# A change to a kernel

A Trainium2 kernel in raw Bass. Each change is traced through the code before it is run; then its result is given, and at the end why.

## The inputs

From the reference program:

~~~python
kernel_name = 'mk_xattn_seq_d1_seqx_r2_0bd140'
~~~

The reference program's inputs, by name, type and shape:

~~~text
x: float32 [16, 512, 512]
ctx_1024: float32 [16, 512, 512]
mask_BxSxS2_ik1: int32 [16, 512, 512]
L0_xattn_Wq: float32 [512, 512]
L0_xattn_bq: float32 [512]
L0_xattn_Wk: float32 [512, 512]
L0_xattn_bk: float32 [512]
L0_xattn_Wv: float32 [512, 512]
L0_xattn_bv: float32 [512]
L0_xattn_Wo: float32 [512, 512]
L0_xattn_bo: float32 [512]
L0_xattn_ln_g: float32 [512]
L0_xattn_ln_b: float32 [512]
~~~

## The kernel

This version passes the check below. Parts that the changes do not touch are left out, as marked.

~~~python
from contextlib import ExitStack
import concourse.bass as bass
from concourse import mybir
FP32 = mybir.dt.float32
FP32R = mybir.dt.float32r
BF16 = mybir.dt.bfloat16
INT32 = mybir.dt.int32
ALU = mybir.AluOpType
ACT = mybir.ActivationFunctionType
AX = mybir.AxisListType
NB = 16
L = 512
H = 512
P = 128
NH = 16
D = H // NH
HG = P // D
NG = NH // HG
NC = L // P
NK = H // P
EPS = 1e-5
SCALE = float(D) ** -0.5
MASKED = float(2 ** 60)
ROOT = float(2 ** 30)
LOWEST = -3.0e38
FULL = 16
UPS = NG * NC
UNITS = NB * UPS
GROUPS = NB * NG
LOOK = 6
START = -15
END = UNITS + 2
LAST = GROUPS - 1
SS, PS, CS, VS, WS = 3, 3, 4, 4, 2
MADE = 2 * NG
AWAKE = {-12: 9, -10: 4, -9: 4, -8: 4, -7: 4, -6: 4}
KEPT = 4
STACKED = 3 * FULL
ROWS_IN = 2 * FULL
class Plan:
    SLOT = {0: ("V", 0, 3), 1: ("O", -1, 0), 2: ("O", -1, 1), 3: ("O", -1, 2), 4: ("O", -1, 3),
            5: ("K", 1, 0), 6: ("Q", 1, 0), 7: ("Q", 1, 1), 8: ("K", 1, 1), 9: ("K", 1, 2),
            10: ("Q", 1, 2), 11: ("Q", 1, 3), 12: ("K", 1, 3), 13: ("V", 1, 0),
            14: ("V", 1, 1), 15: ("V", 1, 2)}
    FIRST_CASTS = {-15: ((0, 0), (0, 1)), -14: ((0, 2), (0, 3)), -13: ((1, 0), (1, 1)),
                   -12: ((1, 2), (1, 3))}
    CASTS = {14: ((1, 0),), 15: ((1, 1),), 0: ((1, 2), (1, 3)), 3: ((0, 0), (0, 1)),
             4: ((0, 2), (0, 3))}
    SPLITS = {1: ((1, 0), (1, 1), (1, 2), (1, 3)), 4: ((0, 0), (0, 1)), 5: ((0, 2), (0, 3))}
    BY_VECTOR = (8, 9, 10)
    MASKS = {13: 0, 14: 1, 15: 2, 1: 3}
    MAKE = {-7: ("K", 0, 2), -6: ("Q", 0, 2), -5: ("Q", 0, 3), -4: ("K", 0, 3)}
    LOADED = (4, 4, 8, 5)
    BIASED = (None, None, 6, 3)
    INVERSE, NORMED, SCALED = (3, 3, 3, 4), (4, 4, 4, 8), (7, 7, 6, 9)
    def __init__(self):
        self.at, self.no, self.qk, self.v, self.o, self.unit = {}, {}, {}, {}, {}, {}
        self.qk_list = []
        for y in range(START, END):
            kind, seq, n = self.SLOT[y % UPS]
            seq += y // UPS
            if not 0 <= seq < NB or y >= UNITS:
                continue
            tile = (kind, seq, n)
            self.at[y], self.unit[tile] = tile, y
            self.no[tile] = len(self.no)
            if kind in "QK":
                self.qk[tile] = len(self.qk_list)
                self.qk_list.append(tile)
            else:
                kinds = self.v if kind == "V" else self.o
                kinds[tile] = len(kinds)
        self.second_bank = [tile for tile, n in self.no.items() if n % 2 and n < 10]
        for n in range(NC):
            self.o["O", NB - 1, n] = NC * (NB - 1) + n
        self.ring = {}
        for y in range(START, END):
            for item in (self.score(y, 0), self.score(y, 1), self.score(y, 2), self.score(y, 3),
                         self.mask(y), self.sums(y)):
                if item:
                    self.ring[item] = len(self.ring)
    def score(self, y, h):
        a = y + LOOK
        return ("A", a // NC, a % NC, h) if 0 <= a < UNITS else None
    def sums(self, y):
        g, k = divmod(y - 4, NC)
        return ("S", g) if k == 0 and 0 <= g < GROUPS else None
    def stack_group(self, y):
        g, k = divmod(y + 8, NC)
        return g if k == 0 and 0 <= g < GROUPS else None
    def mask(self, y):
        s, kc = (y + 3) // UPS, self.MASKS.get(y % UPS)
        return ("M", s, kc) if kc is not None and 0 <= s < NB else None
    def casts(self, y, when):
        if y in self.FIRST_CASTS:
            return [(0, use, t) for use, t in self.FIRST_CASTS[y]]
        seq = y // UPS + (2 if y % UPS > 8 else 1)
        return [(seq, use, t) for use, t in when.get(y % UPS, ())] if 0 < seq < NB else []
    def by_vector(self, tile):
        y = self.unit[tile]
        return y > 0 and y % UPS in self.BY_VECTOR
    def rows_ahead(self, y, leads):
        return [self.at[y + lead] for n, lead in enumerate(leads)
                if lead and self.at.get(y + lead, "-")[0] == "O" and self.at[y + lead][2] == n]
    def rows_due(self, y, lags):
        return [self.at[y - lag] for n, lag in enumerate(lags)
                if self.at.get(y - lag, "-")[0] == "O" and self.at[y - lag][2] == n]
    def max_group(self, y):
        g, k = divmod(y + 2, NC)
        return g if k == 0 and 0 <= g < GROUPS else None
    def tile(self, y):
        return self.at.get(y)
    def before(self, tile):
        same = [y for t, y in self.unit.items() if y < self.unit[tile]
                and (t in self.second_bank) == (tile in self.second_bank)]
        return self.at[max(same)] if same else None
PLAN = Plan()
def cast_no(seq, use, t):
    return 2 * NK * seq + NK * (1 - use if seq else use) + t
def xattn_program(nc, x, xT, cT, mask, WqT, WkT, WvT, WoT, bq, bk, bv, bo, ln_g, ln_b, out):
    w_scratch = nc.dram_tensor("w_scratch", (2 * NG, P, 2, NK, P), FP32, kind="Internal").ap()
    stack_scratch = nc.dram_tensor("stack_scratch", (2, KEPT, 2, P, L), FP32, kind="Internal").ap()
    max_scratch = nc.dram_tensor("max_scratch", (2, HG, 2, HG, NC, D), FP32, kind="Internal").ap()
    with ExitStack() as ctx:
        def sb(name, shape, dt=FP32):
            return ctx.enter_context(nc.sbuf_tensor(name, shape, dt))
        def banks(name, n):
            return ctx.enter_context(nc.psum_tensor(name, [P, n, L], FP32))
        with ExitStack() as landed:
            def land(name, shape):
                return landed.enter_context(nc.sbuf_tensor(name, shape, FP32))
            c_raw, x_raw = land("c_raw", [P, NK, L]), land("x_raw", [P, NK, L])
            wo_raw = land("wo_raw", [P, NK, H])
            mask_raw = land("mask_raw", [P, CS, L]), land("mask_raw2", [P, CS, L])
            bv_all = land("bv_all", [P, NG, P])
        c_lo, x_lo = sb("c_lo", [P, NK, L], FP32R), sb("x_lo", [P, NK, L], FP32R)
        wo_lo = sb("wo_lo", [P, NK, H], FP32R)
# ... lines 138 to 155 left out
        bo_all = sb("bo_all", [P, H])
# ... lines 157 to 171 left out
        proj_bank = banks("proj_bank", 1)
        def sem(name):
            return ctx.enter_context(nc.semaphore(name))
# ... lines 175 to 182 left out
        bv_wide = sem("bv_wide")
        bv_wo = sem("bv_wo")
        bo_ready = sem("bo_ready")
# ... lines 186 to 193 left out
        hi_out, lo_out, v_out, o_out = sem("hi_out"), sem("lo_out"), sem("v_out"), sem("o_out")
# ... lines 195 to 201 left out
        halves_kept, minus_ones = sem("halves_kept"), sem("minus_ones")
# ... lines 203 to 217 left out
        def landing(use, t):
            if use < 2:
                return (c_raw, x_raw)[use][:, t]
            return mask_raw[t % 2][:, 2 + t // 2].bitcast(INT32)
        wk_raw = probs[:, 0].rearrange("p t (n c) -> p t n c", n=NG)
        wq_raw = probs[:, 1].rearrange("p t (n c) -> p t n c", n=NG)
        def by_tile(t):
            return t.rearrange("p n (t c) -> p t n c", t=NK).bitcast(FP32R)
        def make_weights(eng, ops, tile):
            i = PLAN.qk[tile]
            src = (wq_raw if tile[0] == "Q" else wk_raw)[:, :, tile[2]]
            if i >= WS:
                eng.wait_ge(proj_done, PLAN.no[PLAN.qk_list[i - WS]] + 1)
            if i:
                eng.wait_ge(first_lo, i)
            ops.tensor_copy(w_tile[:, i % WS, 0], src).then_inc(first_hi, 1)
            eng.wait_ge(first_hi, i + 1)
            ops.tensor_tensor(w_tile[:, i % WS, 1], src, w_tile[:, i % WS, 0].bitcast(FP32),
                              ALU.subtract).then_inc(first_lo, 1)
        def last_bank(n):
            other = 1 - PLAN.ring["S", LAST] % 2
            return (proj_bank[:, 0], ring[:, other], exp_banks[:, 2], exp_banks[:, 3])[n]
        def bank(tile):
            return (ctx_bank if tile in PLAN.second_bank else proj_bank)[:, 0]
        block = ctx.enter_context(nc.Block())
        @block.sync
        def _(sp):
            def load_weight(w, dst, done):
                sp.dma_start(dst, w.rearrange("(t p) n -> p t n", p=P)).then_inc(done, FULL)
            def load_input(seq, use, tiles=range(NC)):
                if use == 0 and seq:
                    sp.wait_ge(proj_done, PLAN.no["V", seq - 1, NC - 1] + 1)
                elif use == 1 and seq:
                    sp.wait_ge(proj_done, PLAN.no["Q", seq - 1, NG - 1] + 1)
                elif seq >= 2:
                    sp.wait_ge(proj_done, PLAN.no["O", seq - 2, NC - 1] + 1)
                elif seq:
                    sp.wait_ge(wk_scratch, 2 * FULL)
                for t in tiles:
                    sp.dma_start(landing(use, t),
                                 (cT, xT, mask)[use][seq, t * P:(t + 1) * P, :]).then_inc(
                                     in_loaded[use][t], FULL)
            def scratch(w, parts, split, done):
                sp.wait_ge(split, 2)
                for part in range(2):
                    sp.dma_start(w_scratch[w * NG:(w + 1) * NG, :, part].rearrange("n p t c -> p n (t c)"),
                                 parts[part]).then_inc(done, FULL)
            def load_weights(tile):
                i = PLAN.qk[tile]
                if i < MADE:
                    return
                sp.wait_ge(proj_done, PLAN.no[PLAN.qk_list[i - WS]] + 1)
                sp.wait_ge(wk_scratch if tile[0] == "K" else wq_scratch, 2 * FULL)
                w = (0 if tile[0] == "K" else NG) + tile[2]
                sp.dma_start(w_tile[:, i % WS].bitcast(FP32), w_scratch[w]).then_inc(
                    w_loaded[i % WS], FULL)
            def load_row(tile):
                n = PLAN.o[tile]
                if n >= NC:
                    sp.wait_ge(rows_stored[n % NC], FULL * (n // NC))
                else:
                    sp.wait_ge(wq_scratch, 2 * FULL)
                sp.dma_start(rows[:, n % NC], x[tile[1], tile[2] * P:(tile[2] + 1) * P, :]).then_inc(
                    rows_loaded[n % NC], FULL)
            def store_row(tile):
                n = PLAN.o[tile]
                sp.wait_ge(row_done, n + 1)
                sp.dma_start(out[tile[1], tile[2] * P:(tile[2] + 1) * P, :], rows[:, n % NC]
                             ).then_inc(rows_stored[n % NC], FULL)
            load_weight(WkT, probs[:, 0], wk_loaded)
            load_input(0, 0)
            load_weight(WqT, probs[:, 1], wq_loaded)
            load_input(0, 1)
            for dst, src in ((bk_s, bk), (bq_s, bq)):
                sp.dma_start(dst[:, :], src).then_inc(qk_bias_loaded, FULL)
            load_weight(WvT, probs[:, 2], wv_loaded)
            load_input(0, 2)
            def keep_halves(tile):
                g, i = tile[1] * NG + tile[2], PLAN.qk[tile]
                done = (q_stacked if tile[0] == "Q" else k_stacked)
                if g >= KEPT:
                    sp.wait_ge(done[(g - KEPT) % SS], STACKED * ((g - KEPT) // SS + 1))
                kept = stack_scratch[0 if tile[0] == "Q" else 1, g % KEPT]
                sp.wait_ge(hi_out, i + 1)
                sp.dma_start(kept[0], qk_hi[:, :].bitcast(FP32)).then_inc(halves_kept, FULL)
                sp.wait_ge(lo_out, i + 1)
                sp.dma_start(kept[1], qk_lo[:, :].bitcast(FP32)).then_inc(halves_kept, FULL)
            def stack(kind, g):
                if g >= SS:
                    sp.wait_ge(scored, 2 * NC * (g - SS + 1))
                sp.wait_ge(halves_kept, 2 * FULL * (PLAN.qk[kind, g // NG, g % NG] + 1))
                dst, done = (q_stack, q_stacked) if kind == "Q" else (k_stack, k_stacked)
                kept = stack_scratch[0 if kind == "Q" else 1, g % KEPT]
                for part, src in enumerate((0, 1, 0) if kind == "Q" else (0, 0, 1)):
                    sp.dma_start(
                        dst[part * D:(part + 1) * D, g % SS * HG:(g % SS + 1) * HG, :].bitcast(FP32),
                        kept[src].rearrange("(h d) n -> d h n", d=D)).then_inc(done[g % SS], FULL)
            def store_maxes(g):
                sp.wait_ge(max_turned, g + 1)
                if g >= 2:
                    sp.wait_ge(max_loaded[(g - 2) % SS], ROWS_IN * ((g - 2) // SS + 1))
                if g >= SS:
                    sp.wait_ge(scored, 2 * NC * (g - SS + 1))
                sp.dma_start(max_scratch[g % 2].rearrange("b a h c i -> (b a h c) i"),
                             max_turns[:, :]).then_inc(max_stored, FULL)
            def load_maxes(g):
                sp.wait_ge(max_stored, FULL * (g + 1))
                for part in range(2):
                    row = q_stack[3 * D + part:3 * D + part + 1, g % SS * HG:(g % SS + 1) * HG, :]
                    sp.dma_start(
                        row.bitcast(FP32).rearrange("p h (c b i) -> p (h c) b i", c=NC, b=HG),
                        max_scratch[g % 2, :, part:part + 1].rearrange("b a h c i -> a (h c) b i")
                    ).then_inc(max_loaded[g % SS], FULL)
            for y in range(START, END):
                if PLAN.stack_group(y):
                    stack("Q", PLAN.stack_group(y))
                if PLAN.max_group(y) is not None:
                    store_maxes(PLAN.max_group(y))
                tile = PLAN.tile(y + 1)
                if tile and tile[0] in "QK":
                    load_weights(tile)
                tile = PLAN.tile(y - 1)
                if tile and tile[0] in "QK":
                    keep_halves(tile)
                    if PLAN.qk[tile] < 2:
                        stack(tile[0], 0)
                if PLAN.max_group(y) is not None:
                    load_maxes(PLAN.max_group(y))
                if PLAN.stack_group(y + 1):
                    stack("K", PLAN.stack_group(y + 1))
                if y == -1:
                    scratch(1, (total[:, :, :], rows[:, :, :]), wq_split, wq_scratch)
                if y == 0:
                    scratch(0, (ctx_hi[:, :].bitcast(FP32), ctx_lo[:, :].bitcast(FP32)), wk_split,
                            wk_scratch)
                for tile in PLAN.rows_ahead(y, PLAN.LOADED):
                    load_row(tile)
                seq, at = y // UPS + 1, y % UPS
                if at == 1 and 0 < seq < NB:
                    load_input(seq, 0)
                if at in range(6, 6 + NC) and 0 < seq < NB:
                    load_input(seq, 2, (at - 6,))
                if at == 13 and 0 <= seq < NB - 1:
                    load_input(seq + 1, 1)
                if y == 1:
                    load_weight(WoT, wo_raw[:, :, :], wo_loaded)
                    for dst, src in ((bv_s, bv), (bo_all, bo), (g_all, ln_g), (b_all, ln_b)):
                        sp.dma_start(dst[:, :], src).then_inc(consts_loaded, FULL)
                for tile in PLAN.rows_due(y - 1, PLAN.SCALED):
                    store_row(tile)
                if y == UNITS - 2:
                    for n in range(NC - 1):
                        load_row(("O", NB - 1, n))
            load_row(("O", NB - 1, NC - 1))
            for n in range(NC):
                store_row(("O", NB - 1, n))
            for n in range(NC):
                sp.wait_ge(rows_stored[n], FULL * NB)
        @block.gpsimd
        def _(pool):
            ident = total[:, 0, 0:P]
            nc.gpsimd.memset(ident, 0.0).then_inc(consts_made, 1)
            nc.gpsimd.memset(eps_t[:, :], EPS).then_inc(consts_made, 1)
            nc.gpsimd.memset(half_t[:, :], -0.5).then_inc(consts_made, 1)
            nc.gpsimd.memset(ones[:, :], 1.0).then_inc(consts_made, 1)
            nc.gpsimd.memset(masked_t[:, :], MASKED).then_inc(consts_made, 1)
            pool.wait_ge(consts_made, 5)
            nc.gpsimd.affine_select(out=ident, in_=ident, compare_op=ALU.not_equal,
                                    fill=1.0, base=0, pattern=[[-1, P]],
                                    channel_multiplier=1).then_inc(consts_made, 1)
            pool.wait_ge(consts_made, 6)
            nc.gpsimd.tensor_scalar(ident_bf[:, :], ident, -1.0, None,
                                    ALU.mult).then_inc(consts_made, 1)
            def split_lo(seq, use, t):
                hi, lo = ((c_hi, c_lo), (x_hi, x_lo))[use]
                pool.wait_ge(hi_split, cast_no(seq, use, t) + 1)
                nc.gpsimd.tensor_tensor(lo[:, t], landing(use, t), hi[:, t].bitcast(FP32),
                                        ALU.subtract).then_inc(lo_split, 1)
            def add_bias(tile):
                n = PLAN.o[tile]
                pool.wait_ge(bo_ready, 1)
                pool.wait_ge(rows_loaded[n % NC], FULL * (n // NC + 1))
                nc.gpsimd.tensor_tensor(rows[:, n % NC], rows[:, n % NC], bo_all[:, :],
                                        ALU.add).then_inc(row_biased, 1)
            def add_probs(g, k):
                u = g * NC + k
                pool.wait_ge(exps, 2 * u + 2)
                if k == 1:
                    if g >= 1:
                        pool.wait_ge(ring_filled, PLAN.ring["S", g - 1] + 1)
                    else:
                        pool.wait_ge(wq_scratch, 2 * FULL)
                    first = probs[:, (u - 1) % PS]
                else:
                    pool.wait_ge(adds, 4 * g + 1)
                    first = total[:, :, :]
                nc.gpsimd.tensor_tensor(total[:, :, :], first, probs[:, u % PS],
                                        ALU.add).then_inc(adds, 1)
            def add_half(g, wave):
                u = g * NC + 3
                heads = slice(2 - 2 * wave, 4 - 2 * wave)
                pool.wait_ge(exps, 2 * u + wave + 1)
                pool.wait_ge(adds, 4 * g + 2)
                nc.gpsimd.tensor_tensor(total[:, heads], total[:, heads], probs[:, u % PS, heads],
                                        ALU.add).then_inc(adds, 1)
            def split_max(g):
                pool.wait_ge(ring_free, PLAN.ring["A", g, NC - 1, HG - 1] + 1)
                if g >= 1:
                    pool.wait_ge(max_turned, g)
                nc.gpsimd.tensor_copy(max_parts[:, 0], maxes[:, g % 2]).then_inc(max_rounded, 1)
                pool.wait_ge(max_rounded, g + 1)
                nc.gpsimd.tensor_tensor(max_parts[:, 1], maxes[:, g % 2],
                                        max_parts[:, 0].bitcast(FP32),
                                        ALU.subtract).then_inc(max_split, 1)
            def inverse_deviation(tile):
# ... lines 433 to 437 left out
                nc.gpsimd.tensor_tensor(rstd[:, at], moments[:, n % NC, 1:2], eps_t[:, :],
                                        ALU.add).then_inc(eps_added, 1)
                pool.wait_ge(eps_added, n + 1)
                nc.gpsimd.tensor_tensor(rstd[:, at], rstd[:, at], half_t[:, :],
# ... lines 442 to 445 left out
            def scale_row(tile):
                n = PLAN.o[tile]
                pool.wait_ge(row_normed, n + 1)
                if n == 0:
                    pool.wait_ge(consts_loaded, 4 * FULL)
                nc.gpsimd.tensor_tensor(rows[:, n % NC], rows[:, n % NC], g_all[:, :],
                                        ALU.mult).then_inc(row_scaled, 1)
                pool.wait_ge(row_scaled, n + 1)
                nc.gpsimd.tensor_tensor(rows[:, n % NC], rows[:, n % NC], b_all[:, :],
                                        ALU.add).then_inc(row_done, 1)
            def low_weights(src, hi, lo, done):
                pool.wait_ge(done, 1)
                nc.gpsimd.tensor_tensor(lo, src, hi.bitcast(FP32), ALU.subtract).then_inc(done, 1)
            for y in range(START, END):
# ... lines 460 to 481 left out
                if y == 12:
                    pool.wait_ge(bv_wo, 1)
                    pool.wait_ge(wo_split, 1)
                    nc.gpsimd.tensor_tensor(wo_lo[:, :, :], wo_raw[:, :, :],
                                            wo_hi[:, :, :].bitcast(FP32),
                                            ALU.subtract).then_inc(wo_split, 1)
            for n in range(NC):
                m = PLAN.o["O", NB - 1, n]
                pool.wait_ge(bo_ready, 1)
                pool.wait_ge(rows_loaded[n], FULL * (m // NC + 1))
                nc.gpsimd.tensor_tensor(rows[:, n], rows[:, n], bo_all[:, :],
                                        ALU.add).then_inc(tail_biased, 1)
            for n in range(NC):
                inverse_deviation(("O", NB - 1, n))
        @block.scalar
        def _(act):
            def seed(u, wave):
                s, kc = u // UPS, u % NC
                if u % UPS < NC:
                    act.wait_ge(ring_free, PLAN.ring["M", s, kc] + 1)
                if u >= 1:
                    act.wait_ge(exps, 2 * u - 1 + wave)
                else:
                    act.wait_ge(banks_written, 1)
                nc.scalar.copy(exp_banks[:, 2 - 2 * wave:4 - 2 * wave, :],
                               biasT[:, kc:kc + 1, :].to_broadcast([P, 2, L])).then_inc(seeded, 1)
            def convert_mask(s, c):
                words = landing(2, c).bitcast(FP32)
                act.wait_ge(in_loaded[2][c], FULL * (s + 1))
                nc.scalar.activation(words, words.bitcast(INT32), ACT.Square,
                                     scale=ROOT).then_inc(mask_scaled, 1)
                act.wait_ge(mask_scaled, s * NC + c + 1)
                if s >= 1:
                    act.wait_ge(ring_free, PLAN.ring["A", s * NG - 1, c, HG - 1] + 1)
                    act.wait_ge(ring_filled, PLAN.ring["M", s - 1, NC - 1] + 1)
                nc.scalar.activation(bias[:, c], words, ACT.Relu, bias=masked_t[:, 0:1],
                                     scale=-1.0).then_inc(bias_ready, 1)
            def exp(u, wave):
# ... lines 520 to 523 left out
                if u >= PS and wave == 0:
                    g, kc = divmod(u - PS, NC)
                    act.wait_ge(ctx_mm, u - PS + (2 if g == LAST else 1))
                    if g == LAST:
                        pass
# ... lines 529 to 535 left out
            def evacuate(tile):
                kind, seq, n = tile
                act.wait_ge(proj_done, PLAN.no[tile] + 1)
                if kind == "V":
                    m = seq * NC + n
                    if m >= VS:
                        s, kc = divmod(m - VS, NC)
                        act.wait_ge(ctx_mm, s * UPS + 3 * NC + kc + 1)
                    nc.scalar.copy(v[:, m % VS], bank(tile)).then_inc(v_out, 1)
                else:
# ... lines 546 to 553 left out
            def normalise_row(tile):
                n = PLAN.o[tile]
                act.wait_ge(shift_ready, n + 1)
                nc.scalar.activation(rows[:, n % NC], rows[:, n % NC], ACT.Identity,
                                     bias=shift[:, n % NC:n % NC + 1],
                                     scale=rstd[:, n % NC:n % NC + 1]).then_inc(row_normed, 1)
            def cast(seq, use, t):
                act.wait_ge(in_loaded[use][t], FULL * (seq + 1))
                if seq:
                    act.wait_ge(proj_done, PLAN.no[("V", "Q")[use], seq - 1, NC - 1] + 1)
                nc.scalar.copy((c_hi, x_hi)[use][:, t], landing(use, t)).then_inc(hi_split, 1)
            act.wait_ge(consts_made, 5)
            nc.scalar.copy(warm[:, :], eps_t[:, :]).then_inc(table_loaded, 1)
            for y in range(START, END):
                for wave in range(2):
# ... lines 569 to 572 left out
                    tile = PLAN.tile(y - 1)
                    if wave == 0 and tile and tile[0] != "O" and not PLAN.by_vector(tile):
# ... lines 575 to 586 left out
                for c in PLAN.casts(y, PLAN.CASTS):
                    cast(*c)
                for tile in PLAN.rows_due(y, PLAN.NORMED):
                    normalise_row(tile)
                s, c = divmod(y + 8, UPS)
                if c < NC and 0 <= s < NB:
                    convert_mask(s, c)
            for n in range(NC):
                normalise_row(("O", NB - 1, n))
        @block.vector
        def _(dve):
            def split(src, hi, lo, done):
                nc.vector.tensor_copy(hi, src).then_inc(done, 1)
                dve.wait_ge(done, 1)
                nc.vector.tensor_tensor(lo, src, hi.bitcast(FP32), ALU.subtract).then_inc(done, 1)
            nc.vector.memset(k_stack[3 * D:3 * D + 2, :, :].bitcast(FP32),
                             -1.0).then_inc(minus_ones, 1)
            dve.wait_ge(wk_loaded, FULL)
            make_weights(dve, nc.vector, ("K", 0, 0))
            dve.wait_ge(wq_loaded, FULL)
            nc.vector.tensor_scalar(probs[:, 1], probs[:, 1], SCALE, None,
                                    ALU.mult).then_inc(wq_scaled, 1)
            dve.wait_ge(wq_scaled, 1)
            make_weights(dve, nc.vector, ("Q", 0, 0))
            dve.wait_ge(qk_bias_loaded, 2 * FULL)
            nc.vector.tensor_scalar(bq_s[:, :], bq_s[:, :], SCALE, None,
                                    ALU.mult).then_inc(bq_scaled, 1)
            def prologue(y):
                if y == -9:
                    make_weights(dve, nc.vector, ("Q", 0, 1))
                if y == -8:
                    make_weights(dve, nc.vector, ("K", 0, 1))
                if y == -7:
                    dve.wait_ge(wv_loaded, FULL)
                    split(probs[:, 2], wv_hi[:, :, :], wv_lo[:, :, :], wv_split)
                if y == 3:
                    dve.wait_ge(consts_loaded, 4 * FULL)
                    dve.wait_ge(halves_kept, 2 * FULL * MADE)
                    nc.vector.tensor_copy(bv_all[:, :, :], bv_s[:, :].unsqueeze(2).to_broadcast(
                        [P, NG, P])).then_inc(bv_wide, 1)
            def row_max(y, h):
                item = PLAN.score(y, h)
                if not item:
                    return
                _, g, c, _ = item
                n = PLAN.ring[item]
                dve.wait_ge(ring_filled, n + 1)
                if g % NG == 0:
                    dve.wait_ge(bias_ready, g // NG * NC + c + 1)
                if g >= 2 and c == 0 and h == 0:
                    dve.wait_ge(max_split, g - 1)
                nc.vector.tensor_tensor_reduce(
                    out=ring[:, n % 2], in0=ring[:, n % 2], in1=bias[:, c], scale=1.0,
                    scalar=LOWEST, op0=ALU.subtract, op1=ALU.max,
                    accum_out=maxes[:, g % 2, h, c:c + 1]).then_inc(ring_free, 1)
            def turn_max(g):
                dve.wait_ge(max_split, g + 1)
                if g >= 1:
                    dve.wait_ge(max_stored, FULL * g)
                nc.vector.transpose(max_turns[:, :], max_parts[:, :, :, :].rearrange(
                    "p a h c -> p (a h c)").bitcast(FP32)).then_inc(max_turned, 1)
            def bias_output(tile):
                m = PLAN.o[tile]
                dve.wait_ge(proj_done, PLAN.no[tile] + 1)
                nc.vector.tensor_tensor(proj_bank[:, 0], proj_bank[:, 0], bo_all[:, :],
                                        ALU.add).then_inc(o_biased, 1)
            def finish_tile(tile):
                kind, seq, n = tile
                b_ = (bq_s if kind == "Q" else bk_s)[:, n:n + 1]
                if kind == "O":
# ... lines 657 to 660 left out
                    else:
                        dve.wait_ge(proj_done, PLAN.no[tile] + 1)
                        dve.wait_ge(row_biased, 2 * seq + n - 1)
                    nc.vector.tensor_tensor(rows[:, n], proj_bank[:, 0], rows[:, n],
                                            ALU.add).then_inc(o_out, 1)
                    return
                if kind == "V":
                    return
                i = PLAN.qk[tile]
                if PLAN.by_vector(tile):
                    dve.wait_ge(proj_done, PLAN.no[tile] + 1)
                    dve.wait_ge(halves_kept, 2 * FULL * i)
                    nc.vector.tensor_scalar(qk_hi[:, :], proj_bank[:, 0], b_, None,
                                            ALU.add).then_inc(hi_out, 1)
                dve.wait_ge(hi_out, i + 1)
                nc.vector.scalar_tensor_tensor(
                    out=qk_lo[:, :], in0=bank(tile), scalar=b_, in1=qk_hi[:, :].bitcast(FP32),
                    op0=ALU.add, op1=ALU.subtract).then_inc(lo_out, 1)
            def turn_sums(g):
                n = PLAN.ring["S", g]
                dve.wait_ge(ring_filled, n + 1)
                if g >= 1:
                    dve.wait_ge(ctx_split, g)
                nc.vector.transpose(recipT[:, :, :].rearrange("p a q -> p (a q)"),
                                    ring[:, n % 2]).then_inc(ring_free, 1)
            def invert_sums(g):
                dve.wait_ge(ring_free, PLAN.ring["S", g] + 1)
                nc.vector.reciprocal(recip[:, :], recipT[:, :, :].rearrange(
                    "p a (b i) -> p (a b) i", i=D)[:, :, 0]).then_inc(sums_recip, 1)
            def widen_recip(g):
                dve.wait_ge(sums_recip, g + 1)
                nc.vector.transpose(
                    recipT[:, :, :].rearrange("p a (b i) -> p (a b) i", i=D),
                    recip[:, :].unsqueeze(2).to_broadcast([P, L // D, D])).then_inc(recip_wide, 1)
            def normalise_ctx(g):
                dve.wait_ge(recip_wide, g + 1)
                recip_all = recipT[:, :, :].rearrange("p a q -> p (a q)")
                nc.vector.tensor_tensor(recip_all, ctx_bank[:, 0], recip_all,
                                        ALU.mult).then_inc(normed, 1)
            def split_ctx(g):
                dve.wait_ge(normed, g + 1)
                if g < CS:
                    dve.wait_ge(wk_scratch, 2 * FULL)
                else:
                    dve.wait_ge(proj_done, PLAN.no["O", g // NG - 1, NC - 1] + 1)
                if g % NG >= 2:
                    dve.wait_ge(bias_ready, NC * min(g // NG + 2, NB))
                normed_ctx = recipT[:, :, :].rearrange("p a q -> p (a q)")
                nc.vector.tensor_copy(ctx_hi[:, g % CS], normed_ctx).then_inc(ctx_rounded, 1)
                dve.wait_ge(ctx_rounded, g + 1)
                nc.vector.tensor_tensor(ctx_lo[:, g % CS], normed_ctx,
                                        ctx_hi[:, g % CS].bitcast(FP32),
                                        ALU.subtract).then_inc(ctx_split, 1)
            def copy_mask(s, kc):
                n = PLAN.ring["M", s, kc]
                dve.wait_ge(ring_filled, n + 1)
                if s >= 1:
                    dve.wait_ge(seeded, 2 * (s * UPS - NC + kc) + 2)
                nc.vector.tensor_copy(biasT[:, kc], ring[:, n % 2]).then_inc(ring_free, 1)
            def row_statistics(tile):
                n = PLAN.o[tile]
                dve.wait_ge(o_out, n + 1)
                nc.vector.bn_stats(stats[:, n % NC], rows[:, n % NC]).then_inc(row_stats, 1)
            def row_aggregate(tile):
                n = PLAN.o[tile]
                dve.wait_ge(row_stats, n + 1)
                if n >= NC:
                    dve.wait_ge(shift_ready, n - NC + 1)
                nc.vector.bn_aggr(moments[:, n % NC], stats[:, n % NC]).then_inc(row_moments, 1)
            for y in range(START, END):
                prologue(y)
                if PLAN.max_group(y) is not None:
                    turn_max(PLAN.max_group(y))
                row_max(y, 0)
                row_max(y, 1)
                tile = PLAN.tile(y - 1)
                ring_wanted = PLAN.sums(y) or PLAN.mask(y)
                if tile and tile[0] == "O" and tile[2] < 2:
                    bias_output(tile)
                if ring_wanted or y < 0:
                    row_max(y, 2)
                if tile and y >= 0:
                    finish_tile(tile)
                if not ring_wanted and y >= 0:
                    row_max(y, 2)
                row_max(y, 3)
                if tile and y < 0:
                    finish_tile(tile)
                if PLAN.mask(y):
                    copy_mask(*PLAN.mask(y)[1:])
                if PLAN.sums(y):
                    turn_sums(PLAN.sums(y)[1])
                    invert_sums(PLAN.sums(y)[1])
                    widen_recip(PLAN.sums(y)[1])
                    normalise_ctx(PLAN.sums(y)[1])
                    if PLAN.sums(y)[1] == LAST:
                        split_ctx(LAST)
                if tile and tile[0] == "O":
                    row_statistics(tile)
                tile = PLAN.tile(y - 2)
                if tile and tile[0] == "O":
                    row_aggregate(tile)
                if PLAN.sums(y - 1) and PLAN.sums(y - 1)[1] < LAST:
                    split_ctx(PLAN.sums(y - 1)[1])
                if y == 5:
                    dve.wait_ge(bv_wo, 1)
                    nc.vector.tensor_tensor(bo_all[:, :], proj_bank[:, 0], bo_all[:, :],
                                            ALU.add).then_inc(bo_ready, 1)
            def finish_last(n):
                tile, m = ("O", NB - 1, n), PLAN.o["O", NB - 1, n]
                dve.wait_ge(tail_done, n + 1)
                dve.wait_ge(tail_biased, n + 1)
                nc.vector.tensor_tensor(rows[:, n], last_bank(n), rows[:, n],
                                        ALU.add).then_inc(o_out, 1)
                row_statistics(tile)
                row_aggregate(tile)
            def scale_last(n):
                m = PLAN.o["O", NB - 1, n]
                dve.wait_ge(row_normed, m + 1)
                nc.vector.tensor_tensor(rows[:, n], rows[:, n], g_all[:, :],
                                        ALU.mult).then_inc(row_scaled, 1)
                dve.wait_ge(row_scaled, m + 1)
                nc.vector.tensor_tensor(rows[:, n], rows[:, n], b_all[:, :],
                                        ALU.add).then_inc(row_done, 1)
            for n in range(NC):
                finish_last(n)
                if n:
                    scale_last(n - 1)
            scale_last(NC - 1)
        @block.tensor
        def _(pe):
            pe.wait_ge(consts_made, 7)
            def keep_awake(count):
                pe.wait_ge(hi_split, 1)
                for b in range(count):
                    mm = nc.tensor.matmul(exp_banks[:, b % HG], c_hi[:, 0, 0:P], c_hi[:, 0],
                                          start=True, stop=True)
                return mm
            def output_bias():
                pe.wait_ge(v_out, NC)
                pe.wait_ge(wo_loaded, FULL)
                pe.wait_ge(bv_wide, 1)
                for t in range(NK):
                    mm = nc.tensor.matmul(proj_bank[:, 0], bv_all[:, t], wo_raw[:, t],
                                          start=t == 0, stop=t == NK - 1)
                mm.then_inc(bv_wo, 1)
            def score(y, h):
                item = PLAN.score(y, h)
                if not item:
                    return
                _, g, c, _ = item
                n = PLAN.ring[item]
                if n >= 2:
                    pe.wait_ge(ring_free, n - 1)
                if c == 0 and h == 0:
                    pe.wait_ge(q_stacked[g % SS], STACKED * (g // SS + 1))
                    pe.wait_ge(k_stacked[g % SS], STACKED * (g // SS + 1))
                at = g % SS * HG + h
                nc.tensor.matmul(ring[:, n % 2], q_stack[0:3 * D, at, c * P:(c + 1) * P],
                                 k_stack[0:3 * D, at, :], start=True,
                                 stop=True).then_inc(ring_filled, 1)
            def shifted_scores(u, wave):
                if not 0 <= u < UNITS:
# ... lines 824 to 830 left out
                for h in (2 - 2 * wave, 3 - 2 * wave):
                    at = g % SS * HG + h
                    mm = nc.tensor.matmul(exp_banks[:, h],
                                          k_stack[0:3 * D + 2, at, kc * P:(kc + 1) * P],
                                          q_stack[0:3 * D + 2, at, :], start=False, stop=True,
                                          skip_group_check=True)
                mm.then_inc(scored, 1)
            def context(u):
                g, kc = divmod(u, NC)
                m = g // NG * NC + kc
                pe.wait_ge(exps, 2 * u + 2)
                if kc == 0:
                    pe.wait_ge(*((normed, g) if g else (v_out, PLAN.v[PLAN.second_bank[-1]] + 1)))
                if g % NG == 0:
                    pe.wait_ge(v_out, m + 1)
                for h in range(HG):
                    col = (g % NG * HG + h) * D
                    mm = nc.tensor.matmul(ctx_bank[h * D:(h + 1) * D, 0], v[:, m % VS, col:col + D],
                                          probs[:, u % PS, h], start=kc == 0, stop=kc == NC - 1)
                mm.then_inc(ctx_mm, 1)
            def sum_last(u):
                n = PLAN.ring["S", LAST]
                if u % NC == 0:
                    pe.wait_ge(ring_free, n - 1)
                for h in range(HG):
                    mm = nc.tensor.matmul(ring[h * D:(h + 1) * D, n % 2], ones[:, :],
                                          probs[:, u % PS, h], start=u % NC == 0,
                                          stop=u % NC == NC - 1)
                if u % NC == NC - 1:
                    mm.then_inc(ring_filled, 1)
            def sum_probs(g):
                n = PLAN.ring["S", g]
                pe.wait_ge(adds, 4 * g + 4)
                pe.wait_ge(ring_free, n - 1)
                for h in range(HG):
                    mm = nc.tensor.matmul(ring[h * D:(h + 1) * D, n % 2], ones[:, :], total[:, h],
                                          start=True, stop=True)
                mm.then_inc(ring_filled, 1)
            def turn_mask(s, kc):
                n = PLAN.ring["M", s, kc]
                pe.wait_ge(bias_ready, (s + 1) * NC)
                pe.wait_ge(ring_free, n - 1)
                for c in range(NC):
                    mm = nc.tensor.matmul(ring[:, n % 2, c * P:(c + 1) * P],
                                          bias[:, c, kc * P:(kc + 1) * P], ident_bf[:, :],
                                          start=True, stop=True)
                mm.then_inc(ring_filled, 1)
            def output_parts(seq, n, t):
                at, cols = (seq * NG + t) % CS, slice(n * P, (n + 1) * P)
                return [(ctx_hi[:, at, cols], wo_hi[:, t]), (ctx_lo[:, at, cols], wo_hi[:, t]),
                        (ctx_hi[:, at, cols], wo_lo[:, t])]
            def projection(tile, half):
                kind, seq, n = tile
                cols = slice(n * P, (n + 1) * P)
                if half == 0:
                    b = PLAN.before(tile)
                    if b:
                        if b[0] in "QK":
                            pe.wait_ge(lo_out, PLAN.qk[b] + 1)
                        else:
                            pe.wait_ge(v_out if b[0] == "V" else o_out,
                                       (PLAN.v if b[0] == "V" else PLAN.o)[b] + 1)
                    if kind in "QK":
                        i = PLAN.qk[tile]
                        if i < MADE:
                            pe.wait_ge(first_lo, i + 1)
                        else:
                            pe.wait_ge(w_loaded[i % WS], FULL * ((i - MADE) // WS + 1))
                    if kind == "O":
                        pe.wait_ge(ctx_split, seq * NG + 2)
                        if seq == 0:
                            pe.wait_ge(wo_split, 2)
                    elif kind == "V" and seq == 0:
                        pe.wait_ge(wv_split, 2)
                    elif n == 0:
                        pe.wait_ge(hi_split, cast_no(seq, kind == "Q", NK - 1) + 1)
                    if tile == ("K", 1, 0):
                        pe.wait_ge(bo_ready, 1)
                elif kind == "O":
                    pe.wait_ge(ctx_split, (seq + 1) * NG)
                elif n == 0 and kind in "QK":
                    pe.wait_ge(lo_split, cast_no(seq, kind == "Q", NK - 1) + 1)
                parts = []
                for t in range(NK):
                    if kind == "O":
                        parts += output_parts(seq, n, t)
                    elif kind == "V":
                        parts += [(c_hi[:, t, cols], wv_hi[:, t]), (c_lo[:, t, cols], wv_hi[:, t]),
                                  (c_hi[:, t, cols], wv_lo[:, t])]
                    else:
                        hi, lo = (x_hi, x_lo) if kind == "Q" else (c_hi, c_lo)
                        wh, wl = w_tile[:, i_of(tile), 0, t], w_tile[:, i_of(tile), 1, t]
                        parts += [(wh, hi[:, t]), (wl, hi[:, t]), (wh, lo[:, t])]
                if n == 0 and kind in "QK":
                    parts = [p for m, p in enumerate(parts) if m % 3 < 2] + parts[2::3]
                middle = len(parts) // 2 - len(parts) // 12
                for m in range(*((0, middle) if half == 0 else (middle, len(parts)))):
                    a, b = parts[m]
                    mm = nc.tensor.matmul(bank(tile), a, b, start=m == 0,
                                          stop=m == len(parts) - 1)
                if half:
                    mm.then_inc(proj_done, 1)
            def i_of(tile):
                return PLAN.qk[tile] % WS
            def last_output(n, t):
                if n == 0 and t == 0:
                    pe.wait_ge(ctx_split, LAST)
                    pe.wait_ge(o_out, PLAN.o["O", NB - 2, NC - 1] + 1)
                if n == 1 and t == 0:
                    pe.wait_ge(ring_free, PLAN.ring["S", LAST - 1] + 1)
                if n >= 2 and t == 0:
                    pe.wait_ge(exps, 2 * UNITS)
                if n == 0 and t == NK - 1:
                    pe.wait_ge(ctx_split, GROUPS)
                for m, (a, b) in enumerate(output_parts(NB - 1, n, t)):
                    mm = nc.tensor.matmul(last_bank(n), a, b, start=t == 0 and m == 0,
                                          stop=t == NK - 1 and m == 2)
                if t == NK - 1:
                    mm.then_inc(tail_done, 1)
            for y in range(START, END):
                if y < 0 and PLAN.tile(y - 1):
                    projection(PLAN.tile(y - 1), 1)
                if y in AWAKE:
                    mm = keep_awake(AWAKE[y])
                    if y == max(AWAKE):
                        mm.then_inc(banks_written, 1)
                shifted_scores(y, 0)
                score(y, 0)
                score(y, 1)
                if y >= 0 and PLAN.tile(y - 1):
                    projection(PLAN.tile(y - 1), 1)
                shifted_scores(y, 1)
                score(y, 2)
                score(y, 3)
                if 0 <= y - 1 < UNITS:
                    context(y - 1)
                if PLAN.mask(y):
                    turn_mask(*PLAN.mask(y)[1:])
                if PLAN.sums(y) and PLAN.sums(y)[1] < LAST:
                    sum_probs(PLAN.sums(y)[1])
                if y - 1 in range(UNITS - NC, UNITS):
                    sum_last(y - 1)
                if PLAN.tile(y):
                    projection(PLAN.tile(y), 0)
                if y == 4:
                    output_bias()
                if y - UNITS + 3 in (0, 1):
                    for t in range(NK - 1):
                        last_output(y - UNITS + 3, t)
            for t in range(NK - 1):
                last_output(2, t)
            last_output(0, NK - 1)
            last_output(1, NK - 1)
            last_output(2, NK - 1)
            for t in range(NK):
                last_output(3, t)
def kernel(x, ctx_1024, mask_BxSxS2_ik1, L0_xattn_Wq, L0_xattn_bq, L0_xattn_Wk, L0_xattn_bk,
           L0_xattn_Wv, L0_xattn_bv, L0_xattn_Wo, L0_xattn_bo, L0_xattn_ln_g, L0_xattn_ln_b):
    import numpy as np
    import concourse.bacc as bacc
    from concourse.bass_utils import run_bass_kernel_spmd
    def a(t):
        return np.asarray(t)
    def columns(t):
        return np.ascontiguousarray(a(t).reshape(NG, P).T)
    def everywhere(t):
        return np.ascontiguousarray(np.broadcast_to(a(t), (P, H)))
    ins = {
        "x_dram": np.ascontiguousarray(a(x)),
        "xT_dram": np.ascontiguousarray(a(x).transpose(0, 2, 1)),
        "cT_dram": np.ascontiguousarray(a(ctx_1024).transpose(0, 2, 1)),
        "mask_dram": np.ascontiguousarray(a(mask_BxSxS2_ik1)),
# ... lines 1003 to 1012 left out
    }
    nc = bacc.Bacc("TRN2", target_bir_lowering=False, num_devices=1)
    aps = [nc.dram_tensor(n, t.shape, mybir.dt.from_np(t.dtype), kind="ExternalInput").ap()
           for n, t in ins.items()]
    aps.append(nc.dram_tensor("out_dram", (NB, L, H), FP32, kind="ExternalOutput").ap())
# ... lines 1018 to 1021 left out
~~~

## The check

Each version is built for the chip and then run in the instruction-level simulator with its race detector on. The run must end, and the outputs must be finite and agree with the reference within bounds. A version can fail by a data race, a semaphore race, a deadlock, NaN or inf, wrong values, a read of memory that it has not written, or a refusal by the build. The simulator fills memory that was never written with NaN and refuses most reads of bytes that still belong to an earlier tile.

## Change 1, to the kernel above

~~~diff
--- before.py
+++ after.py
@@ -38,10 +38,11 @@
 STACKED = 3 * FULL
 ROWS_IN = 2 * FULL
 class Plan:
-    SLOT = {0: ("V", 0, 3), 1: ("O", -1, 0), 2: ("O", -1, 1), 3: ("O", -1, 2), 4: ("O", -1, 3),
-            5: ("K", 1, 0), 6: ("Q", 1, 0), 7: ("Q", 1, 1), 8: ("K", 1, 1), 9: ("K", 1, 2),
+    SLOT = {0: ("V", 0, 3), 1: ("O", -1, 0), 2: ("O", -1, 1), 3: ("O", -1, 2), 4: ("Q", 1, 0),
+            5: ("K", 1, 0), 6: ("O", -1, 3), 7: ("Q", 1, 1), 8: ("K", 1, 1), 9: ("K", 1, 2),
             10: ("Q", 1, 2), 11: ("Q", 1, 3), 12: ("K", 1, 3), 13: ("V", 1, 0),
             14: ("V", 1, 1), 15: ("V", 1, 2)}
+    FIRST_SLOT = {4: ("O", -1, 3), 5: ("K", 1, 0), 6: ("Q", 1, 0)}
     FIRST_CASTS = {-15: ((0, 0), (0, 1)), -14: ((0, 2), (0, 3)), -13: ((1, 0), (1, 1)),
                    -12: ((1, 2), (1, 3))}
     CASTS = {14: ((1, 0),), 15: ((1, 1),), 0: ((1, 2), (1, 3)), 3: ((0, 0), (0, 1)),
@@ -50,14 +51,15 @@
     BY_VECTOR = (8, 9, 10)
     MASKS = {13: 0, 14: 1, 15: 2, 1: 3}
     MAKE = {-7: ("K", 0, 2), -6: ("Q", 0, 2), -5: ("Q", 0, 3), -4: ("K", 0, 3)}
-    LOADED = (4, 4, 8, 5)
-    BIASED = (None, None, 6, 3)
-    INVERSE, NORMED, SCALED = (3, 3, 3, 4), (4, 4, 4, 8), (7, 7, 6, 9)
+    LOADED = (4, 4, 8, 7)
+    BIASED = (None, None, 6, 5)
+    INVERSE, NORMED, SCALED = (3, 3, 3, 2), (4, 4, 4, 6), (7, 7, 6, 7)
     def __init__(self):
         self.at, self.no, self.qk, self.v, self.o, self.unit = {}, {}, {}, {}, {}, {}
         self.qk_list = []
         for y in range(START, END):
-            kind, seq, n = self.SLOT[y % UPS]
+            kind, seq, n = (self.FIRST_SLOT if y < 0 and y % UPS in self.FIRST_SLOT
+                            else self.SLOT)[y % UPS]
             seq += y // UPS
             if not 0 <= seq < NB or y >= UNITS:
                 continue
@@ -355,8 +357,8 @@
                 seq, at = y // UPS + 1, y % UPS
                 if at == 1 and 0 < seq < NB:
                     load_input(seq, 0)
-                if at in range(6, 6 + NC) and 0 < seq < NB:
-                    load_input(seq, 2, (at - 6,))
+                if at == 7 and 0 < seq < NB:
+                    load_input(seq, 2)
                 if at == 13 and 0 <= seq < NB - 1:
                     load_input(seq + 1, 1)
                 if y == 1:
@@ -624,6 +626,10 @@
                     dve.wait_ge(halves_kept, 2 * FULL * MADE)
                     nc.vector.tensor_copy(bv_all[:, :, :], bv_s[:, :].unsqueeze(2).to_broadcast(
                         [P, NG, P])).then_inc(bv_wide, 1)
+                if y == 7:
+                    dve.wait_ge(bv_wo, 1)
+                    nc.vector.tensor_tensor(bo_all[:, :], proj_bank[:, 0], bo_all[:, :],
+                                            ALU.add).then_inc(bo_ready, 1)
             def row_max(y, h):
                 item = PLAN.score(y, h)
                 if not item:
@@ -762,10 +768,6 @@
                     row_aggregate(tile)
                 if PLAN.sums(y - 1) and PLAN.sums(y - 1)[1] < LAST:
                     split_ctx(PLAN.sums(y - 1)[1])
-                if y == 5:
-                    dve.wait_ge(bv_wo, 1)
-                    nc.vector.tensor_tensor(bo_all[:, :], proj_bank[:, 0], bo_all[:, :],
-                                            ALU.add).then_inc(bo_ready, 1)
             def finish_last(n):
                 tile, m = ("O", NB - 1, n), PLAN.o["O", NB - 1, n]
                 dve.wait_ge(tail_done, n + 1)
@@ -904,7 +906,7 @@
                         pe.wait_ge(wv_split, 2)
                     elif n == 0:
                         pe.wait_ge(hi_split, cast_no(seq, kind == "Q", NK - 1) + 1)
-                    if tile == ("K", 1, 0):
+                    if tile == ("Q", 1, 1):
                         pe.wait_ge(bo_ready, 1)
                 elif kind == "O":
                     pe.wait_ge(ctx_split, (seq + 1) * NG)
@@ -972,7 +974,7 @@
                     sum_last(y - 1)
                 if PLAN.tile(y):
                     projection(PLAN.tile(y), 0)
-                if y == 4:
+                if y == 6:
                     output_bias()
                 if y - UNITS + 3 in (0, 1):
                     for t in range(NK - 1):
~~~

### Trace

1. Hunks in order.
 - `SLOT`: `("Q",1,0)` moves to 4, `("O",-1,3)` to 6. `FIRST_SLOT` keeps the old order at negative y.
 - `LOADED/BIASED/INVERSE/NORMED/SCALED` are re-timed for row 3. `__init__` picks the slot table.
 - sp: mask input goes from one tile per y at 6..9 to all four at 7 (mask landings, `in_loaded[2]`).
 - DVE: the `bo_all` addition moves from the end of y=5 to the start of y=7 (`proj_bank`, `bv_wo`, `bo_ready`).
 - PE: the `bo_ready` wait moves from K(1,0) to Q(1,1). `output_bias()` moves from y=4 to y=6.

2. First trips. y=-12 gives slot 4, O with seq -2, skipped. y=-11 is K(0,0), y=-10 is Q(0,0). The first ten tile numbers, and so `second_bank`, are unchanged. From y=0: V(0,3) at 0; 1..3 are O with seq -1, skipped; y=4 Q(1,0) with qk index 8; y=5 K(1,0) with index 9; y=6 skipped; y=7 Q(1,1).

3. Is Q(1,0) fed early enough at y=4? Its x casts fall at y=-2, -1 and 0, numbered `cast_no(1,1,t)` = 8..11. Half 0 waits `hi_split` 12. Half 1 at y=5 waits `lo_split` 12, served by the splits of y=1. K(1,0) waits 16, with casts at y=3 and 4 and splits at y=4 and 5. The weight load at y=3 waits for `qk_list[6]`, Q(0,3), which is long done, and for `wq_scratch`. K's load waits for `qk_list[7]`, K(0,3). Both feeds hold.

4. Stacks for group 4: K at y=7, Q at y=8. They wait for `halves_kept` 2*16*10 and 2*16*9. `keep_halves` runs for Q(1,0) at y=5 and K(1,0) at y=6, ahead of both on sp. `done` is counted per kind, so the swapped order does no harm.

5. `output_bias` at y=6: who used `proj_bank` last? At y=4 in the old order it was V(0,3), and `pe.wait_ge(v_out, NC)` covered its evacuation. Now K(1,0) ends in `proj_bank` at y=6 through `projection(PLAN.tile(y - 1), 1)`. It is not in `second_bank`, since its number is above 9. The first matmul of `output_bias` has `start=t == 0` and overwrites all 512 columns. Its waits are `v_out` 4, `wo_loaded` 16 and `bv_wide` 1. None of them counts K(1,0)'s evacuation. An ordinary tile would wait `lo_out` for `before(tile)`, here 10. `output_bias` has no such line.

6. Can another chain order it? K(1,0)'s low half is read by DVE in `finish_tile` at y=6: `in0=bank(tile)`, then `lo_out` 10. At y=6 there is neither mask nor sums (6 is not in MASKS, (6-4)%4=2). DVE therefore runs row_max 0, row_max 1, finish_tile, row_max 2, row_max 3. PE's last printed dependence on DVE before `output_bias` is `score(6,3)`, `pe.wait_ge(ring_free, n - 1)`, which needs row_max(6,1) and nothing later. That precedes finish_tile. `context(5)` waits `exps` 12, which comes from ACT. `turn_mask` and `sum_probs` do not run at y=6. So no printed wait puts the DVE read before the PE write.
 Parts of `shifted_scores`, `exp` and `evacuate` are left out. Nothing printed in them waits for `lo_out`. The Trainium skill's PSUM page says that a TensorE write together with a VectorE read of one bank and quadrant is a collision, and that the guard must be a semaphore.

7. `bv_all` is also exposed. DVE writes it at y=3 after `dve.wait_ge(halves_kept, 2 * FULL * MADE)`, which suggests that its bytes are shared with the projection halves; `landed` is a nested stack whose memory later tensors reuse. The allocation lines are left out, so this stays a suspicion. If it holds, Q(1,0) now evacuates over `bv_all` before the read at y=6. The old `bo_ready` wait on K(1,0) kept that out.

8. The DVE addition at y=7 waits `bv_wo` 1 and reads `proj_bank`. Q(1,1) half 0, later on PE at y=7, waits `bo_ready` 1. DVE reaches its prologue without needing that tile. No cycle arises here.

9. Mask input at at=7: for seq 2, y=23, sp waits for O(0,3), now tile 22, whose half 1 runs on PE at y=23. The landings share with ctx slots 2 and 3 only if the left-out lines say so; the wait covers all four loads either way. `convert_mask` first needs one at y=24. The wait itself is closed by PE, if PE arrives there.

10. Does PE arrive there? `split_ctx(4)` runs on DVE at y=21, since `sums(20)` is group 4. It waits `proj_done` for `("O", g // NG - 1, NC - 1)` = O(0,3). The old slot was y=20 with half 1 on PE at y=21 after score(21,1), reachable. The new slot is y=22, with `proj_done` at PE y=23. DVE stands at the end of y=21. PE at y=22 may issue scores 0 and 1, but score(22,2) needs row_max(22,0) from `ring_free`, behind `split_ctx(4)` on the in-order DVE. PE never reaches O(0,3) half 1. This is a cycle on every schedule, if the run gets to y=21.

11. Row 3 re-timing, briefly: tile 22 is loaded at y=15, biased at y=17, reciprocal deviation at y=24, normalised at y=28, stored after y=29. Row n=3's load waits on `rows_stored` as before. These lie beyond the fault at y=21.

12. Weighing. Two faults stand. At y=6 the bias matmuls overwrite `proj_bank` with no order against the DVE read of K(1,0); the missing order is there on every schedule, and it comes first, about fifteen units before the other. At y=21 `split_ctx(4)` and PE block each other for good. A detector that checks ordering should report the first while the run is still moving. The forecast is a data race on `proj_bank`.

Verdict before the run: it fails with a data race (chance of passing: 2 in 100).

### Result

The version failed with a data race.

~~~text
PsumBankConflict: PSUM bank conflict (core 0): Activation READ(proj_bank) and the earlier PE WRITE(proj_bank) both use PSUM bank 7, partitions 0-31, and nothing orders them: the earlier instruction is PE instruction #322 and engine Activation is only synchronized with PE instructions through #313.
Prior Instruction I-13955 :  PE Matmult wait:S[bv_wide]>=1 out=[dt.float32@proj_bank_set:[[512, 128], [1, 512]]] in=[dt.float32@wo_raw_set:[[2048, 128], [1, 512]], dt.float32@bv_all_set:[[512, 128], [1, 128]]] start_tensor_calc=True stop_tensor_calc=False tile_size=(128, 128) tile_position=(0, 0) 
Current Instruction I-4976 : ACT Activation wait:S[halves_kept]>=288 out=[dt.float32r@qk_hi_set:[[512, 128], [1, 512]]] in=[dt.float32@proj_bank_set:[[512, 128], [1, 512]], dt.float32@bk_s_set:[[4, 128], [1, 1]], 1, 0] func=ActivationFunctionType.Identity  update:S[hi_out]++1
~~~

## Trying a fix

Steps 5 and 6: PE #322 is `output_bias`, and Activation, synchronized through PE #313, is evacuating K(1,0), after `halves_kept` 288. The repair must finish the bias before Q(1,0), so that the likely overlap of step 7 closes too, and clear step 10.

~~~diff
--- before.py
+++ after.py
@@ -54,5 +54,5 @@
     LOADED = (4, 4, 8, 7)
     BIASED = (None, None, 6, 5)
-    INVERSE, NORMED, SCALED = (3, 3, 3, 2), (4, 4, 4, 6), (7, 7, 6, 7)
+    INVERSE, NORMED, SCALED = (3, 3, 3, 3), (4, 4, 4, 6), (7, 7, 6, 7)
     def __init__(self):
         self.at, self.no, self.qk, self.v, self.o, self.unit = {}, {}, {}, {}, {}, {}
@@ -627,5 +627,5 @@
                     nc.vector.tensor_copy(bv_all[:, :, :], bv_s[:, :].unsqueeze(2).to_broadcast(
                         [P, NG, P])).then_inc(bv_wide, 1)
-                if y == 7:
+                if y == 4:
                     dve.wait_ge(bv_wo, 1)
                     nc.vector.tensor_tensor(bo_all[:, :], proj_bank[:, 0], bo_all[:, :],
@@ -767,6 +767,8 @@
                 if tile and tile[0] == "O":
                     row_aggregate(tile)
-                if PLAN.sums(y - 1) and PLAN.sums(y - 1)[1] < LAST:
-                    split_ctx(PLAN.sums(y - 1)[1])
+                for lag in (1, 3):
+                    item = PLAN.sums(y - lag)
+                    if item and item[1] < LAST and (item[1] % NG == 0) == (lag == 3):
+                        split_ctx(item[1])
             def finish_last(n):
                 tile, m = ("O", NB - 1, n), PLAN.o["O", NB - 1, n]
@@ -907,5 +909,5 @@
                     elif n == 0:
                         pe.wait_ge(hi_split, cast_no(seq, kind == "Q", NK - 1) + 1)
-                    if tile == ("Q", 1, 1):
+                    if tile == ("Q", 1, 0):
                         pe.wait_ge(bo_ready, 1)
                 elif kind == "O":
@@ -975,5 +977,5 @@
                 if PLAN.tile(y):
                     projection(PLAN.tile(y), 0)
-                if y == 6:
+                if y == 3:
                     output_bias()
                 if y - UNITS + 3 in (0, 1):
~~~

The bias runs at y=3 after `v_out` 4; DVE takes it at y=4, before Q(1,0) starts. `split_ctx(4)` moves to y=23, after the last half of O(0,3), yet before `turn_sums(5)` at y=24. Row 3's inverse moves to y=25, behind its aggregate at y=24, in case Pool's sums likely follow it. The left-out Pool and ACT waits remain the main risk; the printed counts stay in order. Chance of passing: 84 in 100.

The patched version passed the check.

The run confirms that the order as patched passes, though not on a chip. The patch cures the bank conflict. It gives up the bias at y=6 and row 3's inverse at y=24. `split_ctx(0)` is also deferred without need. A wait on `lo_out` 10 in `output_bias` would put both reads of K(1,0) first, but it would leave step 10's deadlock and the possible overlap of step 7. The `INVERSE` hunk and the `bv_all` overlap rest on guesses at left-out lines. No hunk was tested alone, so no run shows that either is needed.

## Why change 1 failed

The deciding rule is in the message and in the Trainium skill's PSUM page: two engines on one bank and quadrant need a semaphore between them.

Before the change, `output_bias()` stood at y=4, after V(0,3), which `pe.wait_ge(v_out, NC)` covers, and K(1,0) then waited for `bo_ready`. The change lets K(1,0) fill `proj_bank` first, and `output_bias()` at y=6 has no wait that covers its evacuation.

A chip could be harmed, depending on timing: that page gives PSUM_COLLISION and mostly wrong data for an overlapping read. Even without overlap, the bias product could replace K(1,0) before it is read.

The trace in hindsight. The trace's forecast was right. Step 5 decided it: "None of them counts K(1,0)'s evacuation". Steps 6 and 12 follow the later DVE low-half read, while the message names the ACT high-half read. The missing `lo_out` 10 would cover both, as DVE waits for `hi_out` first.

Step 11 is false in "These lie beyond the fault at y=21": by its own count, row 3 is loaded at y=15 and biased at y=17. Its remark on `rows_stored` is also wrong for that row: O(0,3) has index 3, below `NC`, so `load_row` waits for `wq_scratch`, and `rows_stored` guards only rows from index 4 on.

Step 6 rested partly on left-out lines; the message settles that nothing there puts the ACT read before the PE write, and so nothing puts the DVE read there either, since it waits for the ACT read. Step 7 is a guess about `bv_all` and stays open.

The deadlock of step 10 follows from the code; no run showed it. The patched version lacks it: `split_ctx(4)` runs at the end of DVE's y=23, by when every `row_max` that PE needs before the last half of O(0,3) has been issued.

To carry over. When tiles of a static schedule are reordered around a one-off user of a shared PSUM bank, recompute which tile last filled that bank and check that the one-off's own waits, or a chain through earlier waits of its engine, put every reader of that tile before it.
